# A change to a kernel

A Trainium2 kernel in Tile. Each change is traced through the code before it is run; then its result is given, and at the end why.

## The inputs

The reference program's inputs, by name, type and shape:

~~~text
L0_attn_query: float32 [2, 1024, 128]
L0_attn_Wq: float32 [128, 128]
L0_attn_Wk: float32 [128, 128]
L0_attn_Wv: float32 [128, 128]
L0_attn_Wo: float32 [128, 128]
L0_attn_lambda_q1: float32 [4]
L0_attn_lambda_k1: float32 [4]
L0_attn_lambda_q2: float32 [4]
L0_attn_lambda_k2: float32 [4]
L0_attn_subln_w: float32 [8]
L0_ffn_W1: float32 [512, 128]
L0_ffn_b1: float32 [512]
L0_ffn_W2: float32 [128, 512]
L0_ffn_b2: float32 [128]
L0_ffn_scale: float32 []
L0_c: float32 [2, 128]
L0_wmod: float32 [128, 768]
L1_attn_wq_w: float32 [128, 128]
L1_attn_wq_b: float32 [128]
L1_attn_wk_w: float32 [128, 128]
L1_attn_wk_b: float32 [128]
L1_attn_wv_w: float32 [128, 128]
L1_attn_wv_b: float32 [128]
L1_attn_wo_w: float32 [128, 128]
L1_attn_wo_b: float32 [128]
L1_ffn_W_r: float32 [128, 128]
L1_ffn_W_k: float32 [128, 128]
L1_ffn_W_v: float32 [128, 128]
L1_ffn_mu_r: float32 [128]
L1_ffn_mu_k: float32 [128]
L1_c: float32 [2, 128]
L1_wmod: float32 [128, 768]
L2_attn_w_kv_down: float32 [128, 128]
L2_attn_w_kv_up: float32 [128, 2048]
L2_attn_w_q: float32 [128, 1024]
L2_attn_w_out: float32 [1024, 128]
L2_ffn_router_w: float32 [64, 128]
L2_ffn_e_bias: float32 [64]
L2_ffn_gate_w: float32 [64, 128, 64]
L2_ffn_up_w: float32 [64, 128, 64]
L2_ffn_down_w: float32 [64, 64, 128]
L2_ffn_sh_gate_w: float32 [128, 256]
L2_ffn_sh_up_w: float32 [128, 256]
L2_ffn_sh_down_w: float32 [256, 128]
L2_c: float32 [2, 128]
L2_wmod: float32 [128, 768]
L3_attn_Wq: float32 [128, 128]
L3_attn_Wk: float32 [128, 128]
L3_attn_Wv: float32 [128, 128]
L3_attn_Wo: float32 [128, 128]
L3_attn_norm_const: float32 [1, 16, 1, 1]
L3_ffn_W1: float32 [512, 128]
L3_ffn_b1: float32 [512]
L3_ffn_W2: float32 [128, 512]
L3_ffn_b2: float32 [128]
L3_ffn_scale: float32 []
L3_c: float32 [2, 128]
L3_wmod: float32 [128, 768]
~~~

## The kernel

This version passes the check below.

~~~python
import math
from contextlib import ExitStack
import numpy as np
import concourse.bass as bass
import concourse.tile as tile
from concourse import bass_utils, mybir
from concourse.masks import make_identity
F32 = mybir.dt.float32
BF = mybir.dt.bfloat16
F16 = mybir.dt.float16
I32 = mybir.dt.int32
AF = mybir.ActivationFunctionType
ALU = mybir.AluOpType
AX = mybir.AxisListType
NOSYNC = mybir.DependencyInfo(mybir.DependencyClass.NoSync, mybir.DependencyReason.DATA)
NB = 2
T = 1024
C = 128
NT = T // 128
LAMBDA_INIT = float(0.8 - 0.6 * np.exp(-0.3 * 12))
NEG = -1.0e30
NP2 = 34
LEAD = (0.3, 0.3, 0.0)
class Net:
    def __init__(self, ctx, tc, ins, out, stop=99):
        self.tc, self.nc, self.I, self.out, self.stop = tc, tc.nc, ins, out, stop
        P = lambda name, bufs, **k: ctx.enter_context(tc.tile_pool(name=name, bufs=bufs, **k))
        self.cp = P("const", 1)
        self.wk = P("work", 1)
        self.psA = P("psA", 3, space=bass.MemoryType.PSUM)
        self.psV = P("psV", 2, space=bass.MemoryType.PSUM)
        self.psS = P("psS", 3, space=bass.MemoryType.PSUM)
        self.dr = P("dr", 2, space=bass.MemoryType.DRAM)
        self.n = 0
    def uid(self, s):
        self.n += 1
        return f"{s}_{self.n}"
    def const(self, shape, dt=F32, tag="c"):
        name = self.uid(tag)
        return self.cp.tile(shape, dt, tag=name, name=name)
    def work(self, shape, dt, tag, bufs=2):
        return self.wk.tile(shape, dt, tag=tag, name=self.uid(tag), bufs=bufs)
    def f4(self, shape=None, dt=F32):
        return self.work(shape or [128, T], dt, "f4", 20)
    def f2(self, shape=None, dt=F32):
        return self.work(shape or [128, 512], dt, "f2", 6)
    def rsm(self, shape, dt=F32):
        return self.work(shape, dt, "rs", 6)
    def rtile(self, shape):
        return self.work(shape, F32, "rt", 4)
    def h2(self, dt=BF):
        return self.work([128, T], dt, "h2", 22)
    def A(self, dt=F32, n=512):
        return self.psA.tile([128, n], dt, tag="A", name=self.uid("A"))
    def S(self, dt=F32, n=512):
        return self.psS.tile([128, n], dt, tag="S", name=self.uid("S"))
    def V(self):
        return self.psV.tile([128, 512], F32, tag="V", name=self.uid("V"))
    def load(self, name, shape=None, dt=F32):
        ap = self.I[name]
        t = self.const(list(shape or ap.shape), dt, tag=name)
        self.nc.sync.dma_start(t, ap)
        return t
    def load_bc(self, name, parts=128):
        ap = self.I[name]
        n = ap.shape[-1]
        t = self.const([parts, n], F32, tag=name)
        self.nc.sync.dma_start(t, ap.to_broadcast([parts, n]))
        return t
    def mm(self, *a, **k):
        return self.nc.tensor.matmul(*a, **k)
    def chain(self, instrs):
        for p, q in zip(instrs, instrs[1:]):
            self.tc.add_manual_dep(q.ins, p.ins.name, NOSYNC, reason="order")
    def weave(self, *gens):
        live = [[g, n, 0, lim] for g, n, lim in gens]
        while live:
            e = min(live, key=lambda e: (e[2] + 0.5) / e[1])
            if e[3] is not None and e[2] >= e[3]:
                live.remove(e)
                continue
            try:
                next(e[0])
                e[2] += 1
            except StopIteration:
                live.remove(e)
    @staticmethod
    def run(gen):
        for _ in gen:
            pass
    def rsqrt(self, out, v, shape, tag, eps=None, mul=None, floor=None):
        nc = self.nc
        def mk(dt, k):
            return self.rsm(shape, dt) if shape[1] > 64 else self.work(shape, dt, tag + k, 2)
        w = mk(F32, "w")
        if floor is not None:
            nc.vector.tensor_scalar(w, v, floor, None, ALU.max)
        else:
            nc.vector.tensor_scalar(w, v, 1.0 if mul is None else mul, eps, ALU.mult, ALU.add)
        u = mk(F32, "u")
        nc.vector.tensor_scalar(u, w, -0.5, None, ALU.mult)
        sh = mk(I32, "s")
        nc.vector.tensor_scalar(sh, w.bitcast(I32), 1, None, ALU.logical_shift_right)
        nc.vector.tensor_scalar(out.bitcast(I32), sh, -1, 0x5F3759DF, ALU.mult, ALU.add)
        t = mk(F32, "t")
        for _ in range(3):
            nc.vector.tensor_tensor(t, out, out, ALU.mult)
            nc.vector.tensor_tensor(t, t, u, ALU.mult)
            nc.vector.scalar_tensor_tensor(out, t, 1.5, out, ALU.add, ALU.mult)
    def setup(self):
        nc, I = self.nc, self.I
        self.x = []
        for b in range(NB):
            xt = self.const([128, NT, C], F32, tag=f"x{b}")
            nc.sync.dma_start(xt, I["x"][b].rearrange("(t p) c -> p t c", p=128))
            self.x.append(xt)
        self.ident = self.const([128, 128], F32, tag="ident")
        make_identity(nc, self.ident)
        self.identb = self.const([128, 128], BF, tag="identb")
        nc.vector.tensor_copy(self.identb, self.ident)
        self.identh = self.const([128, 128], F16, tag="identh")
        nc.vector.tensor_copy(self.identh, self.ident)
        self.ones = self.const([128, 64], F32, tag="ones")
        nc.gpsimd.memset(self.ones, 1.0)
        cT = self.load("cT")
        self.sc = self.const([128, 8], F32, tag="sc")
        nc.scalar.activation(self.sc, cT, AF.Silu)
        self.modS, self.G = {}, {}
        self.mod(0)
        self.vP = []
        for b in range(NB):
            v = self.const([128, NT, 168], F32, tag=f"vP{b}")
            nc.gpsimd.memset(v.rearrange("p a b -> p (a b)"), 1.0)
            self.vP.append(v)
        self.maskk = self.load("maskk")
    def mod(self, l):
        nc, sc = self.nc, self.sc
        wm = self.f4([128, 768])
        nc.sync.dma_start(wm, self.I["wmod"][l])
        a = self.S()
        for i, j in enumerate((0, 1, 3, 4)):
            self.mm(a[:, 2 * i:2 * i + 2], wm[:, j * 128:j * 128 + 128], sc[:, 2 * l:2 * l + 2], start=True, stop=True)
        ms = self.const([128, 4, 2], F32, tag=f"mod{l}")
        nc.vector.tensor_copy(ms.rearrange("p a b -> p (a b)"), a[:, 0:8])
        for i in (1, 3):
            nc.vector.tensor_scalar(ms[:, i, :], ms[:, i, :], 1.0, None, ALU.add)
        self.modS[l] = ms
        g = self.work([128, 2, 2, 128], F32, "gate", 2)
        a = self.S()
        for b in range(NB):
            scb = self.work([128, 128], F32, "scb", 2)
            nc.vector.tensor_copy(scb, sc[:, 2 * l + b:2 * l + b + 1].to_broadcast([128, 128]))
            for i, j in enumerate((2, 5)):
                self.mm(a[:, (2 * b + i) * 128:(2 * b + i) * 128 + 128], scb, wm[:, j * 128:j * 128 + 128], start=True, stop=True)
        gf = g.rearrange("p b i c -> p (b i c)")
        sg = self.f2()
        nc.vector.tensor_scalar(sg, a, 0.0, 2.0, ALU.is_ge, ALU.mult)
        ga = self.f2()
        nc.vector.scalar_tensor_tensor(ga, sg, -1.0, a, ALU.add, ALU.mult)
        nc.vector.tensor_scalar(ga, ga, 0.25, None, ALU.max)
        nc.vector.scalar_tensor_tensor(gf, sg, -1.0, ga, ALU.add, ALU.mult)
        self.G[l] = g
    def ln(self, b, l, which):
        nc, x = self.nc, self.x[b]
        ms = self.modS[l]
        shift, scale = ms[:, 2 * which, b:b + 1], ms[:, 2 * which + 1, b:b + 1]
        st = self.work([128, NT, 6], F32, "lnst")
        mv = self.work([128, NT, 2], F32, "lnmv")
        for t in range(NT):
            nc.vector.bn_stats(st[:, t, :], x[:, t, :])
            nc.vector.bn_aggr(mv[:, t, :], st[:, t, :])
        yield
        rs = self.work([128, NT], F32, "lnrs")
        self.rsqrt(rs, mv[:, :, 1], [128, NT], "lnq", eps=1e-5)
        hT = self.f4()
        for h in range(2):
            a = self.S()
            for i in range(4):
                t = 4 * h + i
                xn = self.work([128, C], F32, "xn", 3)
                nc.vector.tensor_scalar(xn, x[:, t, :], mv[:, t, 0:1], rs[:, t:t + 1], ALU.subtract, ALU.mult)
                nc.tensor.transpose(a[:, i * 128:i * 128 + 128], xn, self.ident)
            if h == 0:
                nc.scalar.activation(hT[:, 0:512], a, AF.Identity, bias=shift, scale=scale)
            else:
                nc.vector.tensor_scalar(hT[:, 512:1024], a, scale, shift, ALU.mult, ALU.add)
            yield
        return hT
    def add_bias(self, b, l, which, bias_bc):
        nc = self.nc
        bg = self.work([128, 128], F32, "bg")
        nc.gpsimd.tensor_tensor(bg, bias_bc, self.G[l][:, b, which, :], ALU.mult)
        nc.gpsimd.tensor_tensor(self.x[b], self.x[b], bg.unsqueeze(1).to_broadcast([128, NT, 128]), ALU.add)
    def gated(self, w, l, b, which, tag="wg", nrep=1):
        o = self.work([128, nrep, 128], F32, tag)
        g = self.G[l][:, b, which, :]
        self.nc.vector.tensor_tensor(o, w, g.unsqueeze(1).to_broadcast([128, nrep, 128]), ALU.mult)
        return o
    def out_proj(self, b, actT, w):
        nc = self.nc
        n = len(actT)
        xf = self.x[b].rearrange("p t c -> p (t c)")
        for h in range(2):
            a = self.S()
            for i in range(4):
                t = 4 * h + i
                for k in range(n):
                    self.mm(a[:, i * 128:i * 128 + 128], actT[k][:, t * 128:t * 128 + 128], w[:, k, :], start=(k == 0), stop=(k == n - 1))
            s = slice(512 * h, 512 * h + 512)
            nc.vector.tensor_tensor(xf[:, s], xf[:, s], a, ALU.add)
            yield
    def proj_parts3(self, w, hT, bias, scale, nm):
        nc = self.nc
        p = [self.h2() for _ in range(3)]
        r = self.f4()
        for h in range(2):
            c = slice(512 * h, 512 * h + 512)
            a = self.A()
            self.mm(a, w, hT[:, c], start=True, stop=True)
            if bias is not None:
                nc.scalar.activation(p[0][:, c], a, AF.Identity, bias=bias)
                nc.vector.scalar_tensor_tensor(r[:, c], a, bias, p[0][:, c], ALU.add, ALU.subtract)
            else:
                nc.scalar.activation(p[0][:, c], a, AF.Copy, scale=scale)
                nc.vector.scalar_tensor_tensor(r[:, c], a, scale, p[0][:, c], ALU.mult, ALU.subtract)
            nc.scalar.copy(p[1][:, c], r[:, c])
            nc.vector.tensor_tensor(p[2][:, c], r[:, c], p[1][:, c], ALU.subtract)
            yield
        d = self.dr.tile([3, 128, T], BF, tag="d" + nm, name=self.uid("d" + nm))
        for i in range(3):
            nc.sync.dma_start(d[i], p[i])
        return d
    def small_attn(self, b, hT, at, wq, wk, wv, nh, qscale, qb, kb, vb, escale, keymask):
        nc, tc = self.nc, self.tc
        kd = yield from self.proj_parts3(wk, hT, kb, 1.0, "k")
        qd = yield from self.proj_parts3(wq, hT, qb, qscale, "q")
        if keymask:
            mrow = self.work([1, T], BF, "h2", 22)
            nc.vector.tensor_scalar(mrow, hT[0:1, :], 0.0, NEG, ALU.is_equal, ALU.mult)
        vP = self.vP[b]
        vPh = vP[:, :, 0:144].rearrange("p t (h d) -> p t h d", d=9)
        for h in range(2):
            a = self.A()
            for i in range(4):
                t = 4 * h + i
                self.mm(a[:, i * 128:i * 128 + 128], hT[:, t * 128:t * 128 + 128], wv, start=True, stop=True)
            av = a.rearrange("p (t h d) -> p t h d", t=4, h=16)
            if vb is None:
                nc.scalar.copy(vPh[:, 4 * h:4 * h + 4, :, 0:8], av)
            else:
                for i in range(4):
                    nc.vector.tensor_tensor(vPh[:, 4 * h + i, :, 0:8], av[:, i], vb.rearrange("p (h d) -> p h d", h=16), ALU.add)
            yield
        nx = 1 if keymask else 0
        R = nx + 2 * nh
        Km, Ke = 96 + nx, 96 + R
        mcol = 4 if keymask else 0
        def stack(g, res):
            qs = self.h2()
            ks = self.h2()
            r0 = 16 * g
            nc.gpsimd.memset(ks[96:96 + R, :], 1.0)
            nc.gpsimd.memset(qs[96:96 + R, :], 1.0)
            row = 0
            for pq, pk in ((0, 0), (0, 1), (0, 2), (1, 0), (1, 1), (2, 0)):
                nc.sync.dma_start(qs[row:row + 16, :], qd[pq, r0:r0 + 16, :])
                nc.sync.dma_start(ks[row:row + 16, :], kd[pk, r0:r0 + 16, :])
                row += 16
            if keymask:
                nc.sync.dma_start(ks[96:97, :], mrow)
            kz = []
            for j in range(nh):
                z = self.h2()
                nc.gpsimd.tensor_scalar(z[0:Ke, :], ks[0:Ke, :], self.maskk[0:Ke, mcol + j:mcol + j + 1], None, ALU.mult)
                kz.append(z)
            yield
            M = self.work([128, NT * nh, 2], F32, "M", 2)
            for t in range(NT):
                for j in range(nh):
                    for h in range(2):
                        sc = self.S()
                        self.mm(sc, qs[0:Km, t * 128:t * 128 + 128], kz[j][0:Km, 512 * h:512 * h + 512], start=True, stop=True)
                        nc.vector.tensor_reduce(M[:, t * nh + j, h:h + 1], sc, axis=AX.X, op=ALU.max, negate=True)
                        yield
            M1 = self.work([128, NT * nh], F32, "M1", 2)
            nc.vector.tensor_tensor(M1, M[:, :, 0], M[:, :, 1], ALU.min)
            MB = self.work([128, NT, R], BF, "MB", 2)
            if nx:
                nc.vector.memset(MB[:, :, 0:1], 1.0)
            mbv = MB[:, :, nx:].rearrange("p t (j two) -> p t j two", two=2)
            M1v = M1.rearrange("p (t j) -> p t j", t=NT)
            nc.vector.tensor_copy(mbv[:, :, :, 0], M1v)
            nc.vector.tensor_tensor(mbv[:, :, :, 1], M1v, mbv[:, :, :, 0], ALU.subtract)
            mt = self.S(BF, T)
            for t in range(NT):
                nc.tensor.transpose(mt[96:96 + R, t * 128:t * 128 + 128], MB[:, t, :], self.identb)
            nc.scalar.copy(qs[96:96 + R, :], mt[96:96 + R, :])
            res.append((qs, kz))
        def attend(G, res):
            heads = heads_of(G, res)
            ev = None
            last = None
            def av(acc, s, P):
                seq = []
                for j in range(4):
                    hv = heads[j][2]
                    seq.append(self.mm(acc[32 * j:32 * j + 32, :], vP[:, s, 9 * hv:9 * hv + 32], P[j // 2][:, j % 2, :], start=(s == 0), stop=(s == NT - 1)))
                self.chain(seq)
            def norm(acc, h):
                ev = self.f2()
                nc.scalar.copy(ev, acc)
                a = self.S()
                for i in range(4):
                    nc.tensor.transpose(a[:, i * 128:i * 128 + 128], ev[:, i * 128:i * 128 + 128], self.ident)
                th = slice(4 * h, 4 * h + 4)
                o = a.rearrange("p (t j d) -> p (t j) d", t=4, j=4)
                rz = self.work([128, 16], F32, "rz", 2)
                nc.vector.reciprocal(rz, o[:, :, 8])
                rzb = rz.unsqueeze(2).to_broadcast([128, 16, 8])
                if nh == 4:
                    rzp = rz.rearrange("p (r two) -> p r two", two=2)
                    nc.vector.tensor_scalar(rzp[:, :, 1], rzp[:, :, 1], self.nlam, None, ALU.mult)
                    n = self.work([128, 16, 8], F32, "on", 2)
                    nc.vector.tensor_tensor(n, o[:, :, 0:8], rzb, ALU.mult)
                    nv = n.rearrange("p (t r two) d -> p t r two d", t=4, two=2)
                    nc.vector.tensor_tensor(at[:, th, 16 * G:16 * G + 16].rearrange("p t (r d) -> p t r d", r=2), nv[:, :, :, 0, :], nv[:, :, :, 1, :], ALU.add)
                else:
                    nc.vector.tensor_tensor(at[:, th, 32 * G:32 * G + 32].rearrange("p t (j d) -> p t j d", j=4), o[:, :, 0:8].rearrange("p (t j) d -> p t j d", j=4), rz.rearrange("p (t j) -> p t j", j=4).unsqueeze(3).to_broadcast([128, 4, 4, 8]), ALU.mult)
            for h in range(2):
                acc = self.V()
                for s in range(NT):
                    P = [self.f4([128, 2, 512]) for _ in range(2)]
                    for j, (qs, kz, hv) in enumerate(heads):
                        sc = self.A()
                        self.mm(sc, kz[0:Ke, s * 128:s * 128 + 128], qs[0:Ke, 512 * h:512 * h + 512], start=True, stop=True)
                        nc.scalar.activation(P[j // 2][:, j % 2, :], sc, AF.Exp, scale=escale)
                        yield
                        if j == 1 and last is not None:
                            av(*last)
                            if s == 0:
                                norm(last[0], 0)
                    last = (acc, s, P)
            av(*last)
            norm(acc, 1)
        npg = 4 // nh
        ng = 8 // npg
        def stacks(G, res):
            for g in range(npg * G, npg * G + npg):
                yield from stack(g, res)
        def heads_of(G, res):
            hs = []
            for i, (qs, kz) in enumerate(res):
                for j in range(nh):
                    h = (npg * G + i) * nh + j
                    hs.append((qs, kz[j], h // 2 if nh == 4 else h))
            return hs
        return stacks, attend
    def attn_out(self, b, at, w):
        nc = self.nc
        aT = self.f4()
        for h in range(2):
            a = self.S()
            for i in range(4):
                nc.tensor.transpose(a[:, i * 128:i * 128 + 128], at[:, 4 * h + i, :], self.ident)
            nc.scalar.copy(aT[:, 512 * h:512 * h + 512], a)
            yield
        yield from self.out_proj(b, [aT], w)
    def a0_setup(self):
        nc = self.nc
        self.w0 = self.load("w0")
        lam = self.load_bc("lam")
        pr = self.const([128, 2, 4], F32, tag="lampr")
        lv = lam.rearrange("p (a k d) -> p a k d", a=2, k=2)
        nc.vector.tensor_tensor(pr, lv[:, :, 0, :], lv[:, :, 1, :], ALU.mult)
        ls = self.const([128, 2], F32, tag="lams")
        nc.vector.tensor_reduce(ls, pr, axis=AX.X, op=ALU.add)
        le = self.const([128, 2], F32, tag="lame")
        nc.scalar.activation(le, ls, AF.Exp)
        self.nlam = self.const([128, 1], F32, tag="nlam")
        nc.vector.tensor_tensor(self.nlam, le[:, 1:2], le[:, 0:1], ALU.subtract)
        nc.vector.tensor_scalar(self.nlam, self.nlam, -LAMBDA_INIT, None, ALU.add)
        sub = self.load("subln")
        self.wo0 = self.const([128, 1, 128], F32, tag="wo0")
        nc.vector.tensor_scalar(self.wo0[:, 0, :], self.w0[:, 3, :], sub, 1.0 - LAMBDA_INIT, ALU.mult, ALU.mult)
    def a0_pre(self, b, U):
        hT = yield from self.ln(b, 0, 0)
        at = U["at"] = self.f4([128, NT, 128])
        U["fn"] = yield from self.small_attn(b, hT, at, self.w0[:, 0, :], self.w0[:, 1, :], self.w0[:, 2, :], 4, 0.5, None, None, None, 1.0, False)
    def a0_post(self, b, U):
        nc = self.nc
        at = U["at"]
        wo = self.gated(self.wo0, 0, b, 0)
        atf = at.rearrange("p t f -> p (t f)")
        sq = self.f4()
        nc.vector.tensor_tensor(sq, atf, atf, ALU.mult)
        ss = self.rsm([128, NT * 16])
        nc.vector.tensor_reduce(ss, sq.rearrange("p (r d) -> p r d", d=8), axis=AX.X, op=ALU.add)
        rr = self.rsm([128, NT * 16])
        self.rsqrt(rr, ss, [128, NT * 16], "rrq", eps=1e-5, mul=0.125)
        av = atf.rearrange("p (r d) -> p r d", d=8)
        nc.vector.tensor_tensor(av, av, rr.unsqueeze(2).to_broadcast([128, NT * 16, 8]), ALU.mult)
        yield from self.attn_out(b, at, wo)
    def f_setup(self, l):
        p = f"f{l}"
        d = dict(b1=self.load(p + "b1"), b2=self.load_bc(p + "b2"), sc=self.load_bc(p + "sc", 8))
        if l == 0:
            self.mk8 = self.load("mk8")
        setattr(self, p, d)
    def ffn(self, b, l):
        nc = self.nc
        d = getattr(self, f"f{l}")
        hT = yield from self.ln(b, l, 1)
        self.add_bias(b, l, 1, d["b2"])
        a = self.S()
        nc.tensor.transpose(a[0:8, 0:128], hT[:, 1:16:2], self.ident)
        nc.tensor.transpose(a[0:8, 128:256], hT[:, 2:17:2], self.ident)
        ev = self.work([8, 128], F32, "ev", 2)
        od = self.work([8, 128], F32, "od", 2)
        nc.vector.tensor_copy(ev, a[0:8, 0:128])
        nc.vector.tensor_scalar(od, a[0:8, 128:256], d["sc"], None, ALU.mult)
        r1 = self.f2([8, 4, 128])
        nc.vector.tensor_tensor(r1, ev.unsqueeze(1).to_broadcast([8, 4, 128]), self.mk8[:, 0:4].unsqueeze(2).to_broadcast([8, 4, 128]), ALU.mult)
        r2 = self.f2([8, 4, 4, 32])
        evc = ev.rearrange("p (i c) -> p c i", c=4)
        for c in range(4):
            nc.vector.tensor_tensor(r2[:, c], evc[:, c].unsqueeze(1).to_broadcast([8, 4, 32]), self.mk8[:, 4:8].unsqueeze(2).to_broadcast([8, 4, 32]), ALU.mult)
        m1, m2 = self.S(), self.S()
        self.mm(m1, od, r1.rearrange("p r i -> p (r i)"), start=True, stop=True)
        self.mm(m2, od, r2.rearrange("p c r i -> p (c r i)"), start=True, stop=True)
        yield
        w1, w2 = self.rtile([128, 512]), self.rtile([128, 512])
        nc.sync.dma_start(w1, self.I[f"f{l}W1"])
        nc.sync.dma_start(w2, self.I[f"f{l}W2"])
        nc.vector.tensor_tensor(w1, w1, m1, ALU.add)
        nc.vector.tensor_tensor(w2, w2, m2, ALU.add)
        w2g = w2.rearrange("p (c o) -> p c o", c=4)
        nc.vector.tensor_tensor(w2g, w2g, self.G[l][:, b, 1, :].unsqueeze(1).to_broadcast([128, 4, 128]), ALU.mult)
        gT = [self.f4() for _ in range(4)]
        gl = []
        for c in range(4):
            for h in range(2):
                a = self.A()
                self.mm(a, w1[:, c * 128:c * 128 + 128], hT[:, 512 * h:512 * h + 512], start=True, stop=True)
                gl.append(nc.scalar.activation(gT[c][:, 512 * h:512 * h + 512], a, AF.Gelu, bias=d["b1"][:, c:c + 1]))
        self.chain(gl)
        yield
        yield from self.out_proj(b, gT, w2g)
    def a1_setup(self):
        self.w1 = self.load("w1")
        self.b1 = self.load("b1")
        self.bv1 = self.load_bc("bv1")
        self.bo1 = self.load_bc("bo1")
    def a1_pre(self, b, U):
        hT = yield from self.ln(b, 1, 0)
        self.add_bias(b, 1, 0, self.bo1)
        at = U["at"] = self.f4([128, NT, 128])
        U["fn"] = yield from self.small_attn(b, hT, at, self.w1[:, 0, :], self.w1[:, 1, :], self.w1[:, 2, :], 2, 1.0, self.b1[:, 0:1], self.b1[:, 1:2], self.bv1, 8.0 ** -0.5, True)
    def a1_post(self, b, U):
        wo = self.gated(self.w1[:, 3:4, :], 1, b, 0)
        yield from self.attn_out(b, U["at"], wo)
    def f1_setup(self):
        self.wf1 = self.load("wf1")
        self.mu1 = self.load("mu1")
        self.mu1c = self.const([128, 2], F32, tag="mu1c")
        self.nc.vector.tensor_scalar(self.mu1c, self.mu1, -1.0, 1.0, ALU.mult, ALU.add)
    def f1(self, b):
        nc = self.nc
        hT = yield from self.ln(b, 1, 1)
        wv = self.work([128, 1, 128], F32, "wg")
        nc.vector.scalar_tensor_tensor(wv[:, 0, :], self.wf1[:, 2, :], 0.5, self.G[1][:, b, 1, :], ALU.mult, ALU.mult)
        xs = []
        for i in range(2):
            xm = self.f4()
            tp = self.f4()
            nc.vector.tensor_scalar(tp[:, 1:T], hT[:, 0:T - 1], self.mu1c[:, i:i + 1], None, ALU.mult)
            nc.vector.memset(tp[:, 0:1], 0.0)
            nc.vector.scalar_tensor_tensor(xm, hT, self.mu1[:, i:i + 1], tp, ALU.mult, ALU.add)
            xs.append(xm)
        kT = self.f4()
        for h in range(2):
            c = slice(512 * h, 512 * h + 512)
            a = self.A()
            self.mm(a, self.wf1[:, 1, :], xs[1][:, c], start=True, stop=True)
            rk = self.f2()
            nc.scalar.activation(rk, a, AF.Relu)
            nc.vector.tensor_tensor(kT[:, c], rk, rk, ALU.mult)
        yield
        xf = self.x[b].rearrange("p t c -> p (t c)")
        for h in range(2):
            c = slice(512 * h, 512 * h + 512)
            a = self.A()
            for i in range(4):
                t = 4 * h + i
                self.mm(a[:, i * 128:i * 128 + 128], xs[0][:, t * 128:t * 128 + 128], self.wf1[:, 0, :], start=True, stop=True)
            th = self.f2()
            nc.scalar.activation(th, a, AF.Tanh, scale=0.5)
            a = self.S()
            for i in range(4):
                t = 4 * h + i
                self.mm(a[:, i * 128:i * 128 + 128], kT[:, t * 128:t * 128 + 128], wv[:, 0, :], start=True, stop=True)
            nc.vector.scalar_tensor_tensor(th, th, 1.0, a, ALU.add, ALU.mult)
            nc.vector.tensor_tensor(xf[:, c], xf[:, c], th, ALU.add)
            yield
    def a2_setup(self):
        nc = self.nc
        self.wkd = self.load("wkd")
        cm = self.load("cmask")
        self.cmb = self.const([128, 2, 128], BF, tag="cmb")
        nc.vector.tensor_copy(self.cmb, cm)
    def a2_pre(self, b, U):
        nc = self.nc
        hT = yield from self.ln(b, 2, 0)
        if b == 0:
            self.w2 = [self.f4() for _ in range(4)]
            for i, nm in enumerate(("wku", "wku", "wq2", "wo2")):
                nc.sync.dma_start(self.w2[i], self.I[nm][:, 1024 * i:1024 * i + 1024] if i < 2 else self.I[nm])
        wk, wv, wq = self.w2[:3]
        wo = self.f4([128, 8, 128])
        nc.vector.tensor_tensor(wo, self.w2[3].rearrange("p (k c) -> p k c", k=8), self.G[2][:, b, 0, :].unsqueeze(1).to_broadcast([128, 8, 128]), ALU.mult)
        yield
        lat = self.f4()
        for h in range(2):
            c = slice(512 * h, 512 * h + 512)
            a = self.A()
            self.mm(a, self.wkd, hT[:, c], start=True, stop=True)
            nc.scalar.copy(lat[:, c], a)
        yTs = []
        def prep(p, res):
            q1 = [self.h2(F16) for _ in range(2)]
            k1 = [self.h2(F16) for _ in range(2)]
            q2, k2 = [self.h2(F16) for _ in range(2)], [self.h2(F16) for _ in range(2)]
            for h in range(2):
                c = slice(512 * h, 512 * h + 512)
                a = self.A()
                self.mm(a, wq[:, p * 128:p * 128 + 128], hT[:, c], start=True, stop=True)
                for u in range(2):
                    r, ro = slice(64 * u, 64 * u + 64), slice(64 - 64 * u, 128 - 64 * u)
                    nc.scalar.activation(q1[u][r, c], a[r], AF.Copy, scale=0.125)
                    nc.vector.scalar_tensor_tensor(q1[u][ro, c], a[r], 0.125, q1[u][r, c], ALU.mult, ALU.subtract)
                a = self.A()
                self.mm(a, wk[:, p * 128:p * 128 + 128], lat[:, c], start=True, stop=True)
                for u in range(2):
                    r = slice(64 * u, 64 * u + 64)
                    nc.scalar.copy(k1[u][r, c], a[r])
                    nc.vector.tensor_tensor(k2[u][r, c], a[r], k1[u][r, c], ALU.subtract)
            for u in range(2):
                r, ro = slice(64 * u, 64 * u + 64), slice(64 - 64 * u, 128 - 64 * u)
                nc.sync.dma_start(k1[u][ro], k1[u][r])
                nc.sync.dma_start(k2[u][ro], k2[u][r])
                nc.sync.dma_start(q2[u], q1[u])
                nc.gpsimd.memset(k2[u][64 - 64 * u:66 - 64 * u], 1.0)
            yield
            v = self.f4([128, NT, 128])
            vf = v.rearrange("p t c -> p (t c)")
            for h in range(2):
                a = self.A()
                for i in range(4):
                    t = 4 * h + i
                    self.mm(a[:, i * 128:i * 128 + 128], lat[:, t * 128:t * 128 + 128], wv[:, p * 128:p * 128 + 128], start=True, stop=True)
                nc.scalar.copy(vf[:, 512 * h:512 * h + 512], a)
            yield
            M = self.work([128, NT * 2, 2], F32, "M2", 2)
            nc.vector.memset(M[:, 0:8, 1:2], 3.0e38)
            for t in range(NT):
                L = 128 * (t + 1)
                for u in range(2):
                    for o in range(0, L, 512):
                        n = min(512, L - o)
                        d = o + n == L
                        sc = self.S()
                        self.mm(sc[:, 0:n], q1[u][:, t * 128:t * 128 + 128], k1[u][:, o:o + n], start=True, stop=not d)
                        if d:
                            self.mm(sc[:, n - 128:n], self.identb, self.cmb[:, 0, :], start=False, stop=True)
                        nc.vector.tensor_reduce(M[:, 2 * t + u, o // 512:o // 512 + 1], sc[:, 0:n], axis=AX.X, op=ALU.max, negate=True)
                        yield
            M1 = self.work([128, NT * 2], F32, "M21", 2)
            nc.vector.tensor_tensor(M1, M[:, :, 0], M[:, :, 1], ALU.min)
            M1 = M1.rearrange("p (t u) -> p t u", u=2)
            MB = self.work([128, NT, 2, 2], F16, "MB2", 2)
            nc.vector.tensor_copy(MB[:, :, :, 0], M1)
            nc.vector.tensor_tensor(MB[:, :, :, 1], M1, MB[:, :, :, 0], ALU.subtract)
            for u in range(2):
                o = 64 - 64 * u
                at = self.S(F16, T)
                for t in range(NT):
                    nc.tensor.transpose(at[o:o + 2, t * 128:t * 128 + 128], MB[:, t, u, :], self.identh)
                nc.scalar.copy(q2[u][o:o + 2, :], at[o:o + 2, :])
            res += [q1, k1, q2, k2, v]
        def attend(p, cur):
            q1, k1, q2, k2, v = cur
            if p % 2 == 0:
                yTs.append([self.f4(), self.f4()])
            yT = yTs[-1]
            last = None
            def av(acc, c, s, P):
                lo = max(128 * s - 512 * c, 0)
                self.chain([self.mm(acc[64 * u:64 * u + 64, lo:], v[:, s, 64 * u:64 * u + 64], P[:, u, lo:], start=(s == 0), stop=(s == 4 * c + 3)) for u in range(2)])
            def norm(acc, c, Z):
                zp = self.S()
                for u in range(2):
                    self.mm(zp[64 * u:64 * u + 64, :], self.ones, Z[:, u, :], start=True, stop=True)
                rz = self.f2()
                nc.vector.reciprocal(rz, zp)
                nc.vector.tensor_tensor(yT[p % 2][:, 512 * c:512 * c + 512], acc, rz, ALU.mult)
            Zs = {}
            for c in range(2):
                acc = self.V()
                Z = Zs[c] = self.f4([128, 2, 512])
                for s in range(4 * c + 4):
                    lo = max(128 * s - 512 * c, 0)
                    n = 512 - lo
                    q0 = 512 * c + lo
                    P = self.f4([128, 2, 512])
                    for u in range(2):
                        sc = self.A()
                        self.mm(sc[:, 0:n], k1[u][:, s * 128:s * 128 + 128], q1[u][:, q0:q0 + n], start=True, stop=False)
                        self.mm(sc[:, 0:n], k2[u][:, s * 128:s * 128 + 128], q2[u][:, q0:q0 + n], start=False, stop=(s < 4 * c))
                        if s >= 4 * c:
                            self.mm(sc[:, 0:128], self.identb, self.cmb[:, 1, :], start=False, stop=True)
                        nc.scalar.activation(P[:, u, lo:], sc[:, 0:n], AF.Exp)
                        yield
                    if s == 0:
                        P0 = P
                    elif s == 1:
                        if lo:
                            nc.scalar.copy(Z[:, :, 0:lo], P0[:, :, 0:lo])
                        nc.gpsimd.tensor_tensor(Z[:, :, lo:], P0[:, :, lo:], P[:, :, lo:], ALU.add)
                    else:
                        nc.gpsimd.tensor_tensor(Z[:, :, lo:], Z[:, :, lo:], P[:, :, lo:], ALU.add)
                    if last is not None:
                        av(*last)
                        if last[1] != c:
                            norm(last[0], 0, Zs[0])
                    last = (acc, c, s, P)
            av(*last)
            norm(acc, 1, Zs[1])
            if p % 2 == 1:
                yield from self.out_proj(b, yT, wo[:, p - 1:p + 1, :])
        U["fn"] = (prep, attend)
    def a2_post(self, b, U):
        return iter(())
    def f2_setup(self):
        nc = self.nc
        self.rt = self.load("rt")
        self.eb = self.load_bc("eb")
        self.sel = self.const([128, 64], F16, tag="sel")
        nc.vector.tensor_copy(self.sel[0:64, :], self.ident[0:64, 0:64])
        nc.vector.tensor_copy(self.sel[64:128, :], self.ident[64:128, 64:128])
        self.tri = self.load_bc("tri")
    def route(self, b, hT):
        nc = self.nc
        a = self.A()
        for t in range(NT):
            self.mm(a[:, t * 64:t * 64 + 64], hT[:, t * 128:t * 128 + 128], self.rt, start=True, stop=True)
        sc = self.rtile([128, NT, 64])
        scf = sc.rearrange("p t e -> p (t e)")
        nc.scalar.activation(scf, a[:, 0:512], AF.Sigmoid)
        sb = self.rtile([128, NT, 64])
        nc.vector.tensor_tensor(sb, sc, self.eb.unsqueeze(1).to_broadcast([128, NT, 64]), ALU.add)
        NG = NT * 8
        hi = sb.rearrange("p t (g e) -> p (t g) e", e=8)
        lo = None
        n = 4
        while n:
            h2 = self.rsm([128, NG, 4])
            l2 = self.rsm([128, NG, 4])
            nc.vector.tensor_tensor(h2[:, :, 0:n], hi[:, :, 0:n], hi[:, :, n:2 * n], ALU.max)
            nc.vector.tensor_tensor(l2[:, :, 0:n], hi[:, :, 0:n], hi[:, :, n:2 * n], ALU.min)
            if lo is not None:
                ml = self.rsm([128, NG, 4])
                nc.vector.tensor_tensor(ml[:, :, 0:n], lo[:, :, 0:n], lo[:, :, n:2 * n], ALU.max)
                nc.vector.tensor_tensor(l2[:, :, 0:n], l2[:, :, 0:n], ml[:, :, 0:n], ALU.max)
            hi, lo = h2, l2
            n //= 2
        gs = self.work([128, NT, 8], F32, "rgs", 1)
        nc.vector.tensor_tensor(gs.rearrange("p t g -> p (t g)"), hi[:, :, 0], lo[:, :, 0], ALU.add)
        yield
        big = self.rtile([128, NT, 64])
        eqm = self.rtile([128, NT, 64])
        for t in range(NT):
            mine = gs[:, t, :].unsqueeze(2).to_broadcast([128, 8, 8])
            other = gs[:, t, :].unsqueeze(1).to_broadcast([128, 8, 8])
            nc.vector.tensor_tensor(big[:, t, :].rearrange("p (a c) -> p a c", a=8), other, mine, ALU.is_gt)
            nc.vector.tensor_tensor(eqm[:, t, :].rearrange("p (a c) -> p a c", a=8), other, mine, ALU.is_equal)
        nc.vector.tensor_tensor(eqm, eqm, self.tri.unsqueeze(1).to_broadcast([128, NT, 64]), ALU.mult)
        nc.vector.tensor_tensor(big, big, eqm, ALU.add)
        rank = self.work([128, NG], F32, "rrank", 1)
        nc.vector.tensor_reduce(rank, big.rearrange("p t (a c) -> p (t a) c", a=8), axis=AX.X, op=ALU.add)
        pen = self.work([128, NG], F32, "rpen", 1)
        nc.vector.tensor_scalar(pen, rank, 4.0, NEG, ALU.is_ge, ALU.mult)
        mk = self.rtile([128, NT, 64])
        nc.vector.tensor_tensor(mk.rearrange("p t (g e) -> p (t g) e", e=8), sb.rearrange("p t (g e) -> p (t g) e", e=8), pen.unsqueeze(2).to_broadcast([128, NG, 8]), ALU.add)
        t8 = self.work([128, NT, 8], F32, "rt8", 1)
        rep = self.rtile([128, NT, 64])
        for t in range(NT):
            nc.vector.max(t8[:, t, :], mk[:, t, :])
            nc.vector.match_replace(rep[:, t, :], t8[:, t, :], mk[:, t, :], -3.0e38)
        nc.vector.scalar_tensor_tensor(rep, rep, -3.0e38, sc, ALU.is_equal, ALU.mult)
        ws = self.work([128, NT], F32, "rws", 1)
        nc.vector.tensor_reduce(ws, rep, axis=AX.X, op=ALU.add)
        nc.vector.tensor_scalar(ws, ws, 1e-20, None, ALU.add)
        nc.vector.reciprocal(ws, ws)
        nc.vector.tensor_tensor(rep, rep, ws.unsqueeze(2).to_broadcast([128, NT, 64]), ALU.mult)
        wT = self.h2(F16)
        for h in range(2):
            c = slice(512 * h, 512 * h + 512)
            a = self.S()
            for i in range(4):
                nc.tensor.transpose(a[0:64, i * 128:i * 128 + 128], rep[:, 4 * h + i, :], self.ident)
            nc.scalar.copy(wT[0:64, c], a[0:64, :])
            nc.vector.tensor_tensor(wT[64:128, c], a[0:64, :], wT[0:64, c], ALU.subtract)
        yield
        return wT
    def moe_pre(self, b, U):
        hT = yield from self.ln(b, 2, 1)
        wT = yield from self.route(b, hT)
        U["moe"] = (hT, wT)
    def moe(self, b, U):
        nc = self.nc
        hT, wT = U["moe"]
        gB = self.G[2][:, b, 1, :]
        acc = [self.V(), self.V()]
        for p in range(NP2):
            w = self.work([128, 3, 128], F32, "moew", 4)
            nc.sync.dma_start(w, self.I["moe"][:, p])
            for h in range(2):
                cs = slice(512 * h, 512 * h + 512)
                ag, au = self.A(), self.A()
                self.mm(ag, w[:, 0, :], hT[:, cs], start=True, stop=True)
                self.mm(au, w[:, 1, :], hT[:, cs], start=True, stop=True)
                sg = self.f2()
                nc.scalar.activation(sg, ag, AF.Silu)
                hid = self.f2()
                if p < 32:
                    wb = self.S()
                    for e in range(2):
                        self.mm(wb[64 * e:64 * e + 64, :], self.sel[:, 2 * p + e:2 * p + e + 1].to_broadcast([128, 64]), wT[:, cs], start=True, stop=True)
                    nc.vector.tensor_tensor(sg, sg, au, ALU.mult)
                    nc.vector.tensor_tensor(hid, sg, wb, ALU.mult)
                else:
                    nc.vector.tensor_tensor(hid, sg, au, ALU.mult)
                seq = []
                for t in range(4):
                    seq.append(self.mm(acc[h][:, t * 128:t * 128 + 128], hid[:, t * 128:t * 128 + 128], w[:, 2, :], start=(p == 0 and t == 0), stop=(p == NP2 - 1 and t == 3)))
                if p == 0:
                    self.chain(seq)
                yield
        for h in range(2):
            y = self.f2([128, 4, 128])
            xb = self.x[b][:, 4 * h:4 * h + 4, :]
            nc.vector.tensor_tensor(y, acc[h].rearrange("p (t c) -> p t c", t=4), gB.unsqueeze(1).to_broadcast([128, 4, 128]), ALU.mult)
            nc.vector.tensor_tensor(xb, xb, y, ALU.add)
    def a3_setup(self):
        nc = self.nc
        self.w3 = self.load("w3")
        self.bd = self.load("bd")
        ncv = self.load("nconst")
        s = self.const([128, 1], F32, tag="ncs")
        nc.scalar.activation(s, ncv, AF.Tanh, scale=0.5)
        ln = math.log(1024.0)
        nc.vector.tensor_scalar(s, s, -0.5 * ln, -0.5 * ln, ALU.mult, ALU.add)
        self.vs = self.const([128, 1], F32, tag="ncv")
        nc.scalar.activation(self.vs, s, AF.Exp)
    def a3(self, b):
        nc = self.nc
        hT = yield from self.ln(b, 3, 0)
        wo = self.gated(self.w3[:, 3:4, :], 3, b, 0)
        wqkv = self.w3[:, 0:3, :].rearrange("p a c -> p (a c)")
        qkv = [self.f4([128, 2, 384]) for _ in range(4)]
        NH = NT * 32
        ss = self.rsm([128, NH])
        for i2 in range(2):
            for t in range(4):
                a = self.A()
                c = (4 * i2 + t) * 128
                self.mm(a[:, 0:384], hT[:, c:c + 128], wqkv, start=True, stop=True)
                nc.scalar.copy(qkv[2 * i2 + t // 2][:, t % 2, :], a[:, 0:384])
            sq = self.f4([128, 4, 256])
            for i in range(2):
                nc.scalar.activation(sq[:, 2 * i:2 * i + 2], qkv[2 * i2 + i][:, :, 0:256], AF.Square)
            nc.vector.tensor_reduce(ss[:, 128 * i2:128 * i2 + 128], sq.rearrange("p t (h d) -> p (t h) d", d=8), axis=AX.X, op=ALU.add)
        yield
        rn = self.rsm([128, NH])
        self.rsqrt(rn, ss, [128, NH], "rn3q", floor=1e-24)
        for t in range(NT):
            v = qkv[t // 2][:, t % 2, 0:256].rearrange("p (h d) -> p h d", d=8)
            nc.vector.tensor_tensor(v, v, rn[:, 32 * t:32 * t + 32].unsqueeze(2).to_broadcast([128, 32, 8]), ALU.mult)
        qT = self.f4()
        for h in range(2):
            a = self.S()
            for i in range(4):
                nc.tensor.transpose(a[:, i * 128:i * 128 + 128], qkv[2 * h + i // 2][:, i % 2, 0:128], self.ident)
            nc.scalar.copy(qT[:, 512 * h:512 * h + 512], a)
        yield
        a = self.A()
        for t in range(NT):
            self.mm(a[:, 0:128], qkv[t // 2][:, t % 2, 256:384], qkv[t // 2][:, t % 2, 128:256], start=(t == 0), stop=(t == NT - 1))
        kv = self.work([128, 128], F32, "kv3", 2)
        nc.vector.scalar_tensor_tensor(kv, a[:, 0:128], self.vs, self.bd, ALU.mult, ALU.mult)
        a = self.S()
        self.mm(a[:, 0:128], kv, wo[:, 0, :], start=True, stop=True)
        m = self.work([128, 1, 128], F32, "m3", 2)
        nc.vector.tensor_copy(m[:, 0, :], a[:, 0:128])
        yield from self.out_proj(b, [qT], m)
    def finish(self, b):
        self.nc.sync.dma_start(self.out[b].rearrange("(t p) c -> p t c", p=128), self.x[b])
    def build(self):
        self.setup()
        self.a0_setup()
        nb = range(NB)
        U = {(i, b): {} for i in range(3) for b in nb}
        pres = (self.a0_pre, self.a1_pre, self.a2_pre)
        posts = (self.a0_post, self.a1_post, self.a2_post)
        nun = (8, 4, 8)
        def mids(i, b):
            if i == 0:
                yield from self.ffn(b, 0)
            elif i == 1:
                yield from self.f1(b)
            if b == 0:
                self.mod(i + 1)
            yield
            if i < 2:
                yield from pres[i + 1](b, U[i + 1, b])
            else:
                yield from self.moe_pre(b, U[2, b])
        def setups(i):
            if i == 0:
                self.f_setup(0)
                yield
                self.a1_setup()
                self.f1_setup()
                yield
                self.a2_setup()
                yield
                self.f2_setup()
                self.a3_setup()
                self.f_setup(3)
        units = [(i, b, g) for i in range(3) for b in nb for g in range(nun[i])]
        steps = (66, 67, 27)
        res = {}
        pos = [0]
        def stream():
            for k, (i, b, g) in enumerate(units):
                r = []
                for _ in U[i, b]["fn"][0](g, r):
                    pos[0] += 1
                    yield
                res[k] = r
                pos[0] += 1
                yield
        cum = np.cumsum([steps[u[0]] for u in units])
        st = stream()
        self.run(self.a0_pre(0, U[0, 0]))
        while 0 not in res:
            next(st)
        bg = None
        for k, (i, b, g) in enumerate(units):
            n = nun[i]
            if g == 0:
                if (i, b) == (0, 0):
                    def start():
                        yield from self.a0_pre(1, U[0, 1])
                        yield from setups(0)
                    bg = start()
                else:
                    pi, pb = (i, 0) if b == 1 else (i - 1, 1)
                    def between(pi=pi, pb=pb):
                        yield from posts[pi](pb, U[pi, pb])
                        yield from mids(pi, pb)
                    bg = between()
            while k not in res:
                next(st)
            gens = [(U[i, b]["fn"][1](g, res.pop(k)), 66 if i < 2 else 26, None)]
            if g < n - 2:
                per = -(-18 // (n - 2))
                gens.append((bg, per, per if g < n - 3 else None))
            if k + 1 < len(units):
                goal = cum[k + 1]
                if k + 2 < len(units):
                    goal += int(LEAD[units[k + 2][0]] * steps[units[k + 2][0]])
                m = int(goal - pos[0])
                if m > 0:
                    gens.append((st, m if k + 2 < len(units) and LEAD[units[k + 2][0]] else 0.8 * m, m))
            self.weave(*gens)
            if g == n - 3:
                self.run(bg)
        def last(b):
            yield from self.a3(b)
            yield from self.ffn(b, 3)
            self.finish(b)
        self.weave((self.moe(0, U[2, 0]), 68, None), (self.moe_pre(1, U[2, 1]), 10, None))
        self.weave((self.moe(1, U[2, 1]), 68, None), (last(0), 20, None))
        self.run(last(1))
_OUTS = [((NB, T, C), "float32")]
def _layout(I):
    f = lambda k: np.asarray(I[k])
    t = lambda k: f(k).T
    d = {}
    d["x"] = f("L0_attn_query")
    d["cT"] = np.concatenate([f(f"L{l}_c") for l in range(4)], 0).T
    d["wmod"] = np.stack([f(f"L{l}_wmod") for l in range(4)])
    d["w0"] = np.stack([t("L0_attn_" + n) for n in ("Wq", "Wk", "Wv", "Wo")], 1)
    d["lam"] = np.concatenate([f("L0_attn_lambda_" + n) for n in ("q1", "k1", "q2", "k2")])[None]
    d["subln"] = np.tile(f("L0_attn_subln_w"), 16)[:, None]
    for l in (0, 3):
        p = f"L{l}_ffn_"
        d[f"f{l}W1"] = t(p + "W1")
        d[f"f{l}W2"] = t(p + "W2").reshape(4, 128, 128).transpose(1, 0, 2).reshape(128, 512)
        d[f"f{l}b1"] = f(p + "b1").reshape(4, 128).T
        d[f"f{l}b2"] = f(p + "b2")[None]
        d[f"f{l}sc"] = f(p + "scale").reshape(1, 1)
    d["w1"] = np.stack([t("L1_attn_" + n) for n in ("wq_w", "wk_w", "wv_w", "wo_w")], 1)
    d["b1"] = np.stack([f("L1_attn_wq_b"), f("L1_attn_wk_b")], 1)
    d["bv1"] = f("L1_attn_wv_b")[None]
    d["bo1"] = f("L1_attn_wo_b")[None]
    d["wf1"] = np.stack([t("L1_ffn_" + n) for n in ("W_r", "W_k", "W_v")], 1)
    d["mu1"] = np.stack([f("L1_ffn_mu_r"), f("L1_ffn_mu_k")], 1)
    d["wkd"] = f("L2_attn_w_kv_down")
    d["wku"] = f("L2_attn_w_kv_up")
    d["wq2"] = f("L2_attn_w_q")
    d["wo2"] = f("L2_attn_w_out").reshape(8, 128, 128).transpose(1, 0, 2).reshape(128, 1024)
    d["rt"] = t("L2_ffn_router_w")
    d["eb"] = f("L2_ffn_e_bias")[None]
    m = []
    for n in ("gate", "up"):
        r = f(f"L2_ffn_{n}_w").transpose(1, 0, 2).reshape(128, 32, 128)
        m.append(np.concatenate([r, f(f"L2_ffn_sh_{n}_w").reshape(128, 2, 128)], 1))
    r = f("L2_ffn_down_w").reshape(32, 128, 128).transpose(1, 0, 2)
    m.append(np.concatenate([r, f("L2_ffn_sh_down_w").reshape(2, 128, 128).transpose(1, 0, 2)], 1))
    d["moe"] = np.stack(m, 2)
    d["w3"] = np.stack([t("L3_attn_" + n) for n in ("Wq", "Wk", "Wv", "Wo")], 1)
    d["nconst"] = np.repeat(f("L3_attn_norm_const").reshape(16), 8)[:, None]
    i = np.arange(128)
    mk = np.zeros((128, 6), np.float32)
    for j in range(4):
        mk[:96, j] = (i[:96] % 16) // 4 == j
        mk[96 + 2 * j:98 + 2 * j, j] = 1
    for j in range(2):
        mk[:96, 4 + j] = (i[:96] % 16) // 8 == j
        mk[96, 4 + j] = 1
        mk[97 + 2 * j:99 + 2 * j, 4 + j] = 1
    d["maskk"] = mk
    mk8 = np.zeros((8, 8), np.float32)
    mk8[np.arange(8), np.arange(8)] = 1
    d["mk8"] = mk8
    cm = np.zeros((128, 2, 128), np.float32)
    cm[:, 0] = np.where(i[None, :] > i[:, None], NEG, 0)
    cm[:, 1] = np.where(i[:, None] > i[None, :], NEG, 0)
    d["cmask"] = cm
    g = np.arange(8)
    d["tri"] = (g[None, :] < g[:, None]).astype(np.float32).reshape(1, 64)
    d["bd"] = (i[:, None] // 8 == i[None, :] // 8).astype(np.float32)
    return {k: np.ascontiguousarray(v) for k, v in d.items()}
def build(nc, arrays, stop=99):
    ins = {k: nc.dram_tensor(f"in_{k}_dram", v.shape, mybir.dt.from_np(v.dtype), kind="ExternalInput").ap() for k, v in arrays.items()}
    outs = [nc.dram_tensor(f"out_{i}_dram", s, mybir.dt.from_np(np.dtype(d)), kind="ExternalOutput").ap() for i, (s, d) in enumerate(_OUTS)]
    with tile.TileContext(nc) as tc, ExitStack() as ctx:
        Net(ctx, tc, ins, outs[0], stop).build()
def kernel(**inputs):
    import concourse.bacc as _bacc
    from concourse.bass_utils import run_bass_kernel_spmd as _run
    nc = _bacc.Bacc("TRN2", target_bir_lowering=False, num_devices=1)
    arrays = _layout(inputs)
    build(nc, arrays)
    r = _run(nc, [{f"in_{k}_dram": v for k, v in arrays.items()}], core_ids=[0])
    return r.results[0]["out_0_dram"]
~~~

## The check

Each version is built for the chip and then run in the instruction-level simulator with its race detector on. The run must end, and the outputs must be finite and agree with the reference within bounds. A version can fail by a data race, a semaphore race, a deadlock, NaN or inf, wrong values, a read of memory that it has not written, or a refusal by the build. The simulator fills memory that was never written with NaN and refuses most reads of bytes that still belong to an earlier tile. Tile gives a tile its slot at its first write; tiles of one tag take their slots in the order in which the code first writes them, while other ready work may be reordered; a deadlock over slots is found when the kernel is built.

## Change 1, to the kernel above

~~~diff
--- before.py
+++ after.py
@@ -20,7 +20,7 @@
 LAMBDA_INIT = float(0.8 - 0.6 * np.exp(-0.3 * 12))
 NEG = -1.0e30
 NP2 = 34
-LEAD = (0.3, 0.3, 0.0)
+LEAD = (0.3, 0.3, 0.15)
 class Net:
     def __init__(self, ctx, tc, ins, out, stop=99):
         self.tc, self.nc, self.I, self.out, self.stop = tc, tc.nc, ins, out, stop
@@ -45,7 +45,7 @@
     def f2(self, shape=None, dt=F32):
         return self.work(shape or [128, 512], dt, "f2", 6)
     def rsm(self, shape, dt=F32):
-        return self.work(shape, dt, "rs", 6)
+        return self.work(shape, dt, "rs", 5)
     def rtile(self, shape):
         return self.work(shape, F32, "rt", 4)
     def h2(self, dt=BF):
@@ -504,6 +504,10 @@
     def a2_setup(self):
         nc = self.nc
         self.wkd = self.load("wkd")
+        o = self.h2(F16)
+        nc.gpsimd.memset(o[0:2, :], 1.0)
+        self.onesh = self.dr.tile([2, T], F16, tag="onesh", name="onesh", bufs=1)
+        nc.sync.dma_start(self.onesh, o[0:2, :])
         cm = self.load("cmask")
         self.cmb = self.const([128, 2, 128], BF, tag="cmb")
         nc.vector.tensor_copy(self.cmb, cm)
@@ -525,10 +529,15 @@
             self.mm(a, self.wkd, hT[:, c], start=True, stop=True)
             nc.scalar.copy(lat[:, c], a)
         yTs = []
+        pend = U["pend"] = []
+        def flush():
+            while pend:
+                pend.pop(0)()
+        U["flush"] = flush
         def prep(p, res):
             q1 = [self.h2(F16) for _ in range(2)]
             k1 = [self.h2(F16) for _ in range(2)]
-            q2, k2 = [self.h2(F16) for _ in range(2)], [self.h2(F16) for _ in range(2)]
+            k2 = [self.h2(F16) for _ in range(2)]
             for h in range(2):
                 c = slice(512 * h, 512 * h + 512)
                 a = self.A()
@@ -543,12 +552,12 @@
                     r = slice(64 * u, 64 * u + 64)
                     nc.scalar.copy(k1[u][r, c], a[r])
                     nc.vector.tensor_tensor(k2[u][r, c], a[r], k1[u][r, c], ALU.subtract)
+                yield
             for u in range(2):
                 r, ro = slice(64 * u, 64 * u + 64), slice(64 - 64 * u, 128 - 64 * u)
                 nc.sync.dma_start(k1[u][ro], k1[u][r])
-                nc.sync.dma_start(k2[u][ro], k2[u][r])
-                nc.sync.dma_start(q2[u], q1[u])
-                nc.gpsimd.memset(k2[u][64 - 64 * u:66 - 64 * u], 1.0)
+                nc.sync.dma_start(k2[u][ro.start + 2:ro.stop], k2[u][r.start + 2:r.stop])
+                nc.sync.dma_start(k2[u][ro.start:ro.start + 2], self.onesh)
             yield
             v = self.f4([128, NT, 128])
             vf = v.rearrange("p t c -> p (t c)")
@@ -573,6 +582,9 @@
                             self.mm(sc[:, n - 128:n], self.identb, self.cmb[:, 0, :], start=False, stop=True)
                         nc.vector.tensor_reduce(M[:, 2 * t + u, o // 512:o // 512 + 1], sc[:, 0:n], axis=AX.X, op=ALU.max, negate=True)
                         yield
+            q2 = [self.h2(F16) for _ in range(2)]
+            for u in range(2):
+                nc.sync.dma_start(q2[u], q1[u])
             M1 = self.work([128, NT * 2], F32, "M21", 2)
             nc.vector.tensor_tensor(M1, M[:, :, 0], M[:, :, 1], ALU.min)
             M1 = M1.rearrange("p (t u) -> p t u", u=2)
@@ -630,15 +642,18 @@
                     if last is not None:
                         av(*last)
                         if last[1] != c:
-                            norm(last[0], 0, Zs[0])
+                            pend.append(lambda a=last[0]: norm(a, 0, Zs[0]))
+                    if s == 2:
+                        flush()
                     last = (acc, c, s, P)
             av(*last)
-            norm(acc, 1, Zs[1])
+            pend.append(lambda: norm(acc, 1, Zs[1]))
             if p % 2 == 1:
-                yield from self.out_proj(b, yT, wo[:, p - 1:p + 1, :])
+                pend.append(lambda: self.run(self.out_proj(b, yT, wo[:, p - 1:p + 1, :])))
         U["fn"] = (prep, attend)
     def a2_post(self, b, U):
-        return iter(())
+        U["flush"]()
+        yield
     def f2_setup(self):
         nc = self.nc
         self.rt = self.load("rt")
@@ -837,7 +852,7 @@
                 self.a3_setup()
                 self.f_setup(3)
         units = [(i, b, g) for i in range(3) for b in nb for g in range(nun[i])]
-        steps = (66, 67, 27)
+        steps = (66, 67, 29)
         res = {}
         pos = [0]
         def stream():
@@ -889,7 +904,10 @@
             yield from self.a3(b)
             yield from self.ffn(b, 3)
             self.finish(b)
-        self.weave((self.moe(0, U[2, 0]), 68, None), (self.moe_pre(1, U[2, 1]), 10, None))
+        def pre1():
+            yield from self.a2_post(1, U[2, 1])
+            yield from self.moe_pre(1, U[2, 1])
+        self.weave((self.moe(0, U[2, 0]), 68, None), (pre1(), 10, None))
         self.weave((self.moe(1, U[2, 1]), 68, None), (last(0), 20, None))
         self.run(last(1))
 _OUTS = [((NB, T, C), "float32")]
~~~

### Trace

1. The hunks, in order.
- `LEAD[2]` goes from 0.0 to 0.15: `st` runs ahead into the next layer-2 `prep`; tags h2, f4, A, S.
- `rsm`: tag "rs" goes from 6 to 5 slots.
- `a2_setup`: new h2 tile `o`, a memset of `o[0:2]`, DRAM tile `onesh` [2,1024] F16, one DMA.
- `a2_pre`: new `pend`, `flush`, `U["flush"]`.
- `prep`: `q2` leaves the head; one new `yield` per `h`.
- `prep`: the `k2` mirror DMA shrinks to 62 rows; the ones come by DMA from `onesh`; the memset goes.
- `prep`: `q2` and its DMA move behind the `M` loop.
- `attend`: `norm` and `out_proj` are deferred; `flush()` at `s == 2`; tags V, S, f4, f2.
- `a2_post` flushes; `steps[2]` becomes 29; `pre1` calls `a2_post(1)`.

2. Step count. `prep` yields 2 (new) + 1 + 1 + the `M` loop. That loop gives 4·2·1 = 8 for t=0..3 and 4·2·2 = 16 for t=4..7, so 24. The total is 28, plus 1 in `stream`, which is 29. The old count was 26+1 = 27. Both agree with the constants.

3. Does `prep(0)` of a batch start before `U[2,b]["fn"]` exists? Units 24..31 are (2,0,g) and 32..39 are (2,1,g). The lead is `int(0.15*29)` = 4 steps into unit k+2. Unit 24 is entered at k=22, which is (1,1,2). `a2_pre(0)` sits in the `bg` of (1,1), finished by `self.run(bg)` at `g == n - 3` = 1, k=21. Unit 32 is entered at k=30, and `a2_pre(1)` is finished at g=5, k=29. Both names exist in time.

4. `onesh`. `setups(0)` runs in the `bg` of (0,0), long before any `prep`. The memset starts at partition 0 in SBUF, which GpSimd may write. `nc.sync.dma_start(self.onesh, o[0:2, :])` is F16 to F16, so there is no cast on the HWDGE queue. It is traced before every read of `onesh`, and `o` is released after it.

5. Is every row of `k2[u]` written? For u=0, `r`=0:64 and `ro`=64:128. The vector op writes rows 0:64, the DMA writes 66:128 from 2:64, and `onesh` writes 64:66. For u=1, `r`=64:128 and `ro`=0:64: rows 2:64 come from 66:128, and 0:2 from `onesh`. These are the rows the old memset covered (`64 - 64 * u:66 - 64 * u`). All 128 rows are written, with the values unchanged.

6. `q2`. `dma_start(q2[u], q1[u])` is traced after `q1` is complete and before `nc.scalar.copy(q2[u][o:o + 2, :], ...)`. The write-after-write on rows o:o+2 is a traced dependency on one tile, so the maximum rows land last.

7. Tag "rs" at 5. In `rsqrt` with `shape[1] > 64`, the caller holds `ss` and `rr`, then come `w`, `u`, `sh`, `t`: six tiles. In `a0_post`: `ss` slot 1, `rr` first written after `sh`. In write order: `ss`, `w`, `u`, `sh`, `rr`, `t`. `t` is the sixth. `ss` is last read by the op that writes `w`, and `w` by the op that writes `sh`; both come earlier. `a3` has the same shape. In `route`: n=4 takes h2,l2; n=2 takes h2,l2,ml, five live; n=1 writes h2 sixth, when the n=4 pair and `ml` have had their last reads. No `yield` lies inside these spans except `ss` in `a3`, and `route` is not woven with `a3`. Five slots suffice.

8. Late binding in the lambdas. `lambda a=last[0]` fixes the c=0 accumulator. `Zs`, `acc`, `yT` and `p` belong to the call of `attend` that made them; after the loop `acc` is the c=1 tile, and `Zs[1]` is set. Each `norm` gets the right operands.

9. Flush order. In `attend(p)`, c=1, s=0 appends norm c=0, flushed at c=1, s=2. Norm c=1 and `out_proj` are flushed in `attend(p+1)` at c=0, s=2, first in first out. `out_proj` therefore follows both norms of p and of p−1. `yTs.append` for p+1 makes new tiles and leaves the old `yT` alone.

10. Tag V has 2 slots. In `attend(p+1)`, c=0: the old c=1 `acc` is held, and the new `acc` is first written at s=1 by `av`. That is two. The c=1 `acc` is first written at c=1, s=1, after the flush at c=0, s=2 released the old tile, while the c=0 `acc` waits for s=2. That is two again, so no cycle inside a batch.

11. V across batches. After `attend(7)` of batch 0, the c=1 `acc` waits for `a2_post(0)`, the first step of `bg` at k=32. There `per` = 3, and the weave keys are 0.5/26 for `attend` and 0.5/3 = 0.167 for `bg`. `bg` first runs once `attend` has made about four steps, near c=0, s=2. The c=1 `acc` is not written before step 11. The flush is traced ahead of it.

12. V at the tail. `moe(0)` takes `acc = [self.V(), self.V()]` while batch 1's last `acc` is held. Keys: `moe` (n+0.5)/68, `pre1` 0.5/10 = 0.05. `moe` runs steps 0, 1, 2 (0.007, 0.022, 0.037) before `pre1`, so `acc[1]` is first written before the flush is traced. Is this a cycle? The write waits for the release by `norm`, which needs an S tile `zp` and an f2 tile `rz`, written in tag order after three `wb`, three `sg` and three `hid`. S: each `wb` is released by `hid = sg*wb`, which needs no V. f2 has 6 slots: the three `sg` are released after their `hid`; `hid` of step 0 and 2 feed `acc[0]`, which has the free slot; only `hid` of step 1 is held. `rz` gets a slot, `norm` runs, V is freed, and `acc[1]` proceeds. This needs ready work to pass a blocked write, which the check states Tile does. With the slot given at first write, the chained `acc[1]` matmuls are simply placed after `zp`.

13. Order on `x`. `a2_post(b)` precedes `moe_pre(b)` in both `between` and `pre1`, so `ln` reads `x[b]` after the last `out_proj`. `mids(2,0)` calls `self.mod(3)`; tag "gate" has 2 slots and `G[2]` and `G[3]` are the live pair.

14. Tag h2, 22 slots. Unit k holds 8, unit k+1 at most 8, the lead of k+2 adds 6: 22. During k=33..39 `wT` of batch 0 is also held, making 23 at the peak. The blocked `k2` write waits on `attend(k)`, whose inputs are already written; its A tiles traced later are the concern. Is the peak real? `st` has weight m of about 29 against 26, so its last four steps, the lead, fall at keys above 0.86, where `attend` is at step 23 or later of 24 yields. Keys: step 26 of 29 is 25.5/29 = 0.879, after `attend` steps up to 22.5/26 = 0.865, so 23 are traced. The 24th, key 0.904, comes before the next `st` step at 0.914. One `sc` tile follows. The lead's first step takes two A tiles and blocks at most one of 3 slots, so the last `sc` still gets one, and the h2 tiles of unit k are released.

15. Tag f4, 20 slots. Held: `w2` 3, `wo`, `hT`, `lat`, up to three `v`, four `yT`, two `Z`, three `P`: 18. With `moe` `hT` or the second batch's `wo`, `hT`, `lat` it nears 21 to 22 only if all peaks coincide; the third `v` comes at the very end, when the old `yT` pair is flushed. `P` tiles release progressively. This count is not exact and is the open risk.

16. Forecast. No data, value or legality fault follows from the printed lines. The possible failure is a slot deadlock, in f4 during the batch overlap or in V at the tail. The riskiest new access is the first write of `acc[1]` in `moe(0)`; it is closed by `U["flush"]()` in `pre1`, whose `zp` and `rz` find free slots by step 12. A pass is the likelier result.

Verdict before the run: it passes the check (chance of passing: 62 in 100).

### Result

The version passed the check.

## Why change 1 passed

A near version was refused by the build:

~~~text
ValueError: Not enough space for pool "work" with 172.96875 kb per partition, max_allocated=0 in MemoryType.SB. There was 171.9375 kb per partition left
  Pool allocated at kernel.py:27
  line 978, in kernel: build(nc, arrays)
  line 971, in build: with tile.TileContext(nc) as tc, ExitStack() as ctx:
~~~

From that version to this one:

~~~diff
--- before.py
+++ after.py
@@ -46,5 +46,5 @@
         return self.work(shape or [128, 512], dt, "f2", 6)
     def rsm(self, shape, dt=F32):
-        return self.work(shape, dt, "rs", 6)
+        return self.work(shape, dt, "rs", 5)
     def rtile(self, shape):
         return self.work(shape, F32, "rt", 4)
@@ -505,6 +505,8 @@
         nc = self.nc
         self.wkd = self.load("wkd")
-        self.onesh = self.const([2, T], F16, tag="onesh")
-        nc.gpsimd.memset(self.onesh, 1.0)
+        o = self.h2(F16)
+        nc.gpsimd.memset(o[0:2, :], 1.0)
+        self.onesh = self.dr.tile([2, T], F16, tag="onesh", name="onesh", bufs=1)
+        nc.sync.dma_start(self.onesh, o[0:2, :])
         cm = self.load("cmask")
         self.cmb = self.const([128, 2, 128], BF, tag="cmb")
@@ -903,5 +905,8 @@
             yield from self.ffn(b, 3)
             self.finish(b)
-        self.weave((self.moe(0, U[2, 0]), 68, None), (self.moe_pre(1, U[2, 1]), 10, None))
+        def pre1():
+            yield from self.a2_post(1, U[2, 1])
+            yield from self.moe_pre(1, U[2, 1])
+        self.weave((self.moe(0, U[2, 0]), 68, None), (pre1(), 10, None))
         self.weave((self.moe(1, U[2, 1]), 68, None), (last(0), 20, None))
         self.run(last(1))
~~~

SBUF space was the tightest place. The near version held the ones rows as `self.const([2, T], F16, tag="onesh")`: 1024 × 2 B = 2 KiB per partition, taken in pool "const" ahead of "work". Its message gives the rule: a pool must fit what is left. "work" needed 172.96875 kb and 171.9375 kb remained, short by 1.03125 KiB.

Two edits close the gap, both reckoned from the code. `self.dr.tile([2, T], F16, tag="onesh", ...)` puts the rows in DRAM, staged through one of the 22 existing "h2" slots. That returns 2 KiB, so 173.9375 KiB is left. `self.work(shape, dt, "rs", 5)` drops one slot of 1 KiB, the size of `[128, NG, 4]` and `[128, NH]` in F32, so "work" needs 171.96875 KiB. The margin is 1.96875 KiB. The DRAM move alone would leave 0.96875 KiB; the slot cut alone would still be 32 bytes short (both not run). The third hunk, `pre1`, changes no pool size; it traces the last deferred `norm` and `out_proj` of batch 1, which the near version left in `pend`.

Five slots hold because the sixth first write in `rsqrt`, `t`, comes after `ss` has had its last read in the op that writes `w`. The run of this version is a simulator pass and settles nothing about the chip.

The trace in hindsight. Steps 4, 5 and 7 decided it; no step summed SBUF, the near version's fault.
Step 7 stands: the n=4 pair and the `ml` of n=2 have all had their last reads before n=1 writes `h2`.
Step 11 stands: `bg` (key 0.167) starts after four steps, the last at s=1, u=1, just ahead of s=2.
Step 14, "During k=33..39": `wT` is first written in the seventh step of `bg`, which makes three steps per unit from k=32, so at k=34; and no lead runs after k=37, so the count of 23 applies to k=34..37. The weave keys of that step are right.
Step 15, "`w2` 3": `self.w2[3]` is read again in `a2_pre(1)`, so four `w2` tiles are held until then. "Four `yT`" is too many: the old pair is read out by the flush at c=0, s=2, before `norm` first writes the new pair.
Steps 12 and 15 rested on scheduling guesses; the build found no slot deadlock in V, h2 or f4.

To carry over. When a change adds a constant to a kernel whose SBUF pools are nearly full, count its free-dimension bytes against what is left for the later pool, however few partitions it uses. When it cuts a tag's slots to make room, list the tag's first writes in order and find the last read that frees a slot for each.
